# A change to a kernel

A Trainium2 kernel in Tile for eight cores. Each change is traced through the code before it is run; then its result is given, and at the end why.

## The inputs

From the reference program:

~~~python
kernel_name = 'mk_prb_d1_jaxref_r8_4fb7e9'
~~~

The reference program's inputs, by name, type and shape, before any split over the cores:

~~~text
L0_attn_x: bfloat16 [1, 2048, 128]
L0_attn_w_qkv: bfloat16 [3072, 128]
L0_attn_w_fproj: bfloat16 [64, 32]
L0_attn_b_fproj: bfloat16 [64]
L0_attn_w_out: bfloat16 [128, 1024]
L0_attn_b_out: bfloat16 [128]
L0_ffn_w_router: bfloat16 [8, 128]
L0_ffn_w_gate: bfloat16 [256, 128]
L0_ffn_w_down: bfloat16 [8, 128, 256]
~~~

## The kernel

This version passes the check below. Parts that the changes do not touch are left out, as marked.

~~~python
import numpy as np
import ml_dtypes
from concourse import mybir
import concourse.bass as bass
from concourse.libnrt import PhysicalAddress
from concourse.replica_groups import get_dma_mask_from_physical, logical_to_physical_core_id
F = mybir.ActivationFunctionType
A = mybir.AluOpType
AX = mybir.AxisListType
BF = mybir.dt.bfloat16
F32 = mybir.dt.float32
N = 2048
D = 128
NT = 16
HD = 64
NE = 8
# ... lines 17 to 21 left out
def _tables():
# ... lines 23 to 28 left out
    cs = np.stack([np.tile(cos, (2, 1)), np.tile(sin, (2, 1))], axis=1)
# ... lines 30 to 32 left out
    ident = np.eye(128)
    tri = np.triu(np.ones((128, 128)), 1)
    return cs.astype(bf), four.astype(bf), np.concatenate([ident, tri], axis=1).astype(bf)
def _peers(arm):
    first = arm.logical - arm.logical % 8
    phys = [logical_to_physical_core_id(first + r, arm.node_id_4) for r in range(8)]
    return arm.logical % 8, arm.pa.phys, phys
def kernel(tc, ins, outs):
# ... lines 41 to 57 left out
    with (
        tc.sbuf_pool(name="const", bufs=1) as cp,
        tc.sbuf_pool(name="work", bufs=2) as wk,
        tc.psum_pool(name="ps", bufs=2) as ps,
# ... lines 62 to 72 stand in the diff
        cm = cp.tile([128, 256], BF, name="cm")
        ident = cm[:, 0:128]
        tri = cm[:, 128:256]
        wqk = cp.tile([128, 3, D], BF, name="wqk")
        cs = cp.tile([128, 2, N], BF, name="cs")
# ... lines 78 to 83 left out
        wds = cp.tile([128, NE, 256], BF, name="wds")
# ... lines 85 to 117 left out
        vaug = cp.tile([128, NT, 2, 65], BF, name="vaug")
# ... lines 119 to 123 left out
        xn = cp.tile([128, 9, D], BF, name="xn")
        xnT = cp.tile([128, N], BF, name="xnT")
        fenc = cp.tile([128, N], BF, name="fenc")
        qT = cp.tile([128, N], BF, name="qT")
        kT = cp.tile([128, N], BF, name="kT")
        recvA = cp.tile([128, 8, 256], BF, name="recvA")
        recvB = cp.tile([128, 8, 544], BF, name="recvB")
# ... lines 131 to 133 left out
        base = cp.tile([128, 2, D], F32, name="base")
        woT = cp.tile([128, 8, D], BF, name="woT")
# ... lines 136 to 139 left out
        wdT = cp.tile([128, 2, NE, D], BF, name="wdT")
# ... lines 141 to 144 left out
        warm = cp.tile([128, 512], BF, name="warm")
# ... lines 146 to 155 left out
        def head_weights(tw):
            nc.scalar.copy(wT[:, 0:3, :], tw[:, 0:384].rearrange("p (j d) -> p j d", j=3))
            src = tw[:, 0:256].rearrange("p (g i two) -> p g i two", g=4, two=2)
            dst = wT[:, 3:5, :].rearrange("p j (h two i) -> p (j h) two i", h=2, two=2)
            nc.scalar.mul(dst[:, :, 0, :], src[:, :, :, 1], -1.0)
            nc.scalar.copy(dst[:, :, 1, :], src[:, :, :, 0])
        def rs(i0, i1):
            sl = slice(i0, i1)
# ... lines 164 to 166 left out
        def norm(i, eng):
            eng.tensor_scalar(
                xn[:, i, :], xt[:, i, :], mv[:, i, 0:1], rstd[:, i : i + 1], op0=A.subtract, op1=A.mult
            )
        def xtr_mm(dst, c):
            for j in range(4):
                nc.tensor.transpose(dst[:, 128 * j : 128 * j + 128], xn[:, 4 * c + j, :], ident)
        def fe_mm(dst, c):
            nc.tensor.matmul(dst, wft[:], four[:, 512 * c : 512 * c + 512], start=True, stop=True)
# ... lines 176 to 188 stand in the diff
            for j in range(4):
                i = 4 * c + j
                nc.tensor.matmul(
                    dst[:, 128 * j : 128 * j + 128], xnT[:, 128 * i : 128 * i + 128], wT[:, 2, :], start=True, stop=True
                )
        v_done = set()
# ... lines 195 to 206 stand in the diff
                acc = ep.tile([128, NT, D], F32, name="acc")
                w3 = ep.tile([128, 3, D], BF, name="w3")
                qt = ep.tile([128, 128], BF, name="qt")
                wor = ep.tile([128, 128], BF, name="wor")
                fo = ep.tile([128, NT, D], BF, name="fo")
                pe = ep.tile([128, 2, 1024], BF, name="pe")
                pT = ep.tile([128, NT, 128], BF, name="pT")
                on = ep.tile([128, 2, 64], BF, name="on")
                oT = ep.tile([128, 128], BF, name="oTx")
                sm = ep.tile([128, 8], F32, name="sm")
                ht = ep.tile([128, 2, 128], BF, name="ht")
                eg = ep.tile([128, 2, 128], F32, name="eg")
                ye = ep.tile([128, NE, D], F32, name="yx")
                nc.sync.dma_start(out=xa[:], in_=xv)
                with tc.For_i(0, NT, 1) as i:
                    row = bass.ds(i, 1)
                    nc.vector.tensor_copy(qt[:], xnT[:, bass.ds(i * 128, 128)])
                    ph = S[0][:, 0, 0:256].rearrange("p (a t) -> p a t", a=2)
# ... lines 225 to 248 left out
                with tc.For_i(0, 8, 1) as r:
                    nc.sync.dma_start(
                        out=w3[:],
                        in_=wqkv[:, :].rearrange("(j o) d -> o j d", j=3)[bass.ds(r * 128, 128), :, :],
                    )
                    tw = S[2][:].bitcast(BF)[:, 0, :]
                    for j in range(3):
# ... lines 256 to 266 stand in the diff
                        for h in range(2):
                            hs = slice(64 * h, 64 * h + 64)
                            for c in range(4):
                                nc.tensor.matmul(
                                    S[c // 2][:, c % 2, :], qt[hs, :], kT[hs, 512 * c : 512 * c + 512],
# ... lines 272 to 279 left out
                            for k in range(2):
                                nc.scalar.activation(
                                    pe[:, k, :], S[k][:].rearrange("p a b -> p (a b)"), F.Exp,
                                    bias=sm[:, 3:4], scale=0.125, accum_out=sm[:, 4 + k : 5 + k],
                                )
                            tp = S[2][:].bitcast(BF).rearrange("p a b -> p (a b)")
                            for t in range(NT):
                                nc.tensor.transpose(
                                    tp[:, 128 * t : 128 * t + 128], pe[:, t // 8, 128 * (t % 8) : 128 * (t % 8) + 128], ident
                                )
# ... lines 290 to 309 stand in the diff
            ) as cc,
            tc.manual_schedule(engines={PE, ACT, DVE, POOL}),
        ):
            sem_a, sem_r, sem_b, sem_x = cc.sems[0], cc.sems[1], cc.sems[2:5], cc.sems[5]
            def warmup(dst, n):
                for _ in range(n):
                    nc.tensor.matmul(dst, warm[:, 0:128], warm[:], start=True, stop=True)
            def bn(i):
                nc.vector.bn_stats(st[:, i, :], xt[:, i, :])
            def ag(i):
# ... lines 320 to 326 stand in the diff
                ag(i)
# ... lines 328 to 341 stand in the diff
            xtr_mm(tx, 0)
            bn(7)
            bn(8)
            nc.vector.tensor_copy(xnT[:, 0:512], tx[:, 0:512])
            for i in range(4, 9):
                ag(i)
# ... lines 348 to 432 stand in the diff
                    in0=ov[:, :, :, 0:64],
                    in1=rec.unsqueeze(3).to_broadcast([128, 2, n, 64]),
                    op=A.mult,
                )
                return on
            def guard(i0, n):
                rec = recall[:, i0 : i0 + n, :]
                ge = wk.tile([128, n, 2], F32, name=f"ge{n}")
                nc.vector.tensor_scalar(ge[:], rec, 1.0 / SAFE, None, op0=A.is_ge)
                nc.vector.scalar_tensor_tensor(
                    out=flags[:, i0 : i0 + n, :], in0=rec, scalar=SAFE, in1=ge[:], op0=A.is_le, op1=A.mult
# ... lines 444 to 504 stand in the diff
                            pp[:, 128 * u : 128 * u + 128],
                            recvA[:, r, 128 * u : 128 * u + 128],
                            woT[:, r, :],
# ... lines 508 to 513 left out
                for arm in tc.SwitchCoreId([POOL]):
                    me, here, phys = _peers(arm)
                    if me == 0:
                        nc.gpsimd.tensor_copy(resall[:, 0, :, :], res[:])
                        inc = sum(get_dma_mask_from_physical(phys[r], here).bit_count() for r in range(1, 8))
                        cc.wait_inc(sem_r, inc, acquire=[resall[:]])
                    else:
                        pa = PhysicalAddress.from_phys(phys[0], node_id=arm.node_id_4)
                        cc.remote_dma(
                            resall[:, me, :, :],
                            res[:],
                            remote_sem=sem_r,
                            pid=pa.pnc,
                            routing_id=pa.rid,
                            dma_engine_mask=get_dma_mask_from_physical(here, phys[0]),
                        )
                nc.sync.dma_start(out=ov_out[:, 0:12, :], in_=resall[:, 0:6, :, :].rearrange("p r j d -> p (r j) d"))
# ... lines 531 to 537 stand in the diff
                            pp[:, 128 * u : 128 * u + 128],
                            recvB[:, r, c0 + 128 * u : c0 + 128 * u + 128],
                            woT[:, r, :],
# ... lines 541 to 543 left out
                fo = wk.tile([128, n, D], BF, name=f"fo{n}")
                nc.vector.tensor_tensor(
                    out=fo[:],
                    in0=pp[:, 0 : 128 * n].rearrange("p (u d) -> p u d", u=n),
                    in1=resall[:].rearrange("p r j d -> p (r j) d")[:, i0 : i0 + n, :],
                    op=A.add,
                )
# ... lines 551 to 557 stand in the diff
                nc.vector.tensor_copy(wrT[:], tr[:, 0:8])
                nc.vector.tensor_copy(wgT[:], tr[:, 128:384])
            lg = cp.tile([128, NT, NE], F32, name="lg")
            mx = [cp.tile([128, NT], F32, name=f"m{k}") for k in range(2)]
            sel = cp.tile([128, NT, NE], BF, name="sel")
            eqs = [cp.tile([128, NT, NE], BF, name=f"eq{k}") for k in range(2)]
            rank = cp.tile([128, NE], BF, name="rank")
            for e in range(NE):
                nc.gpsimd.memset(rank[:, e : e + 1], float(NE - e))
            lg2 = cp.tile([128, NT, NE], F32, name="lg2")
            fmx = [cp.tile([128, NT], BF, name=f"fm{k}") for k in range(2)]
            def first_max(k, cur):
                eq, bc = eqs[k], [128, NT, NE]
                tt(eq[:], cur[:], mx[k][:].unsqueeze(2).to_broadcast(bc), A.is_ge)
                tt(eq[:], eq[:], rank[:].unsqueeze(1).to_broadcast(bc), A.mult)
# ... lines 573 to 579 stand in the diff
                    )
                nc.vector.tensor_copy(lg[:], pl[:, 0:128].rearrange("p (i e) -> p i e", e=NE))
            def r_first():
                nc.vector.tensor_reduce(mx[0][:], lg[:], axis=AX.X, op=A.max)
                tt(lgE[:], lg[:], mx[0][:].unsqueeze(2).to_broadcast([128, NT, NE]), A.subtract)
                first_max(0, lg)
            def r_second():
# ... lines 587 to 592 left out
            def r_sum():
                nc.gpsimd.tensor_tensor(out=sel[:], in0=eqs[0][:], in1=eqs[1][:], op=A.add)
                inc = cp.tile([128, NT, NE], BF, name="inc")
                nc.gpsimd.memset(inc[:, 0, :], 0.0)
                for i in range(1, NT):
                    nc.gpsimd.tensor_tensor(out=inc[:, i, :], in0=inc[:, i - 1, :], in1=sel[:, i - 1, :], op=A.add)
                tot = cp.tile([128, NE], BF, name="tot")
                nc.gpsimd.tensor_tensor(out=tot[:], in0=inc[:, NT - 1, :], in1=sel[:, NT - 1, :], op=A.add)
# ... lines 601 to 607 stand in the diff
                posn = cp.tile([128, NT, NE], F32, name="posn")
                nc.vector.tensor_tensor(
                    out=posn[:], in0=inc[:], in1=room[:].unsqueeze(1).to_broadcast([128, NT, NE]), op=A.add
                )
                nc.vector.scalar_tensor_tensor(
                    out=posn[:], in0=posn[:], scalar=float(CAP), in1=sel[:], op0=A.is_lt, op1=A.mult
# ... lines 614 to 623 left out
                nc.vector.tensor_tensor(
                    out=comb[:], in0=comb[:], in1=ksum[:].unsqueeze(2).to_broadcast([128, NT, NE]), op=A.mult
                )
            def f_wd(g):
# ... lines 628 to 636 stand in the diff
            sg = cp.tile([128, 512], F32, name="sg")
            hs = cp.tile([128, 512], F32, name="hs")
# ... lines 639 to 645 stand in the diff
                    )
# ... lines 647 to 654 stand in the diff
                    nc.vector.tensor_scalar(sg[:], sg[:], 1.0, None, op0=A.add)
                nc.vector.reciprocal(sg[:, sl], sg[:, sl])
                nc.gpsimd.tensor_tensor(
                    out=hT[:].rearrange("p a t -> p (a t)")[:, sl], in0=hs[:, sl], in1=sg[:, sl], op=A.mult
                )
            def f_own():
                nc.vector.tensor_copy(xo[:], xnT[:, bass.ds(vpid * 256, 256)])
# ... lines 662 to 828 stand in the diff
            nc.vector.tensor_reduce(low[:], pg[0:1, 0, 0:256], axis=AX.X, op=A.min)
            nc.vector.tensor_scalar(bad[:], low[:], 127.5, None, op0=A.is_lt)
        unsafe = nc.values_load(bad[0:1, 0:1], min_val=0, max_val=1)
        with tc.If(unsafe > 0):
            exact()
~~~

## The check

Each version is built for the chip and then run in the instruction-level simulator with its race detector on. The run must end, and the outputs must be finite and agree with the reference within bounds. A version can fail by a data race, a semaphore race, a deadlock, NaN or inf, wrong values, a read of memory that it has not written, or a refusal by the build. The simulator fills memory that was never written with NaN and refuses most reads of bytes that still belong to an earlier tile. Tile gives a tile its slot at its first write; tiles of one tag take their slots in the order in which the code first writes them, while other ready work may be reordered; a deadlock over slots is found when the kernel is built.

## Change 1, to the kernel above

~~~diff
--- before.py
+++ after.py
@@ -62,11 +62,11 @@
     ):
         nc.scalar.preload_act_table_set("natural_log_exp_and_others")
         S = [ps.tile([128, 2, 512], F32, tag=f"s{k}", bufs=1, name=f"s{k}") for k in range(3)]
-        O = ps.tile([128, 2, 512], F32, tag="o", bufs=1, name="o")
-        pick = [0]
+        O = ps.tile([128, 512], F32, tag="o", bufs=1, name="o")
+        X = ps.tile([128, 512], F32, tag="x", bufs=1, name="x")
+        bank = [X[:]]
         def slot(dt=F32):
-            t = S[pick[0]]
-            return t if dt == F32 else t[:].bitcast(dt)
+            return bank[0] if dt == F32 else bank[0].bitcast(dt)
         xt = cp.tile([128, 9, D], BF, name="xt")
         xb = cp.tile([128, 2, D], BF, name="xb")
         xv = x[0, :, :].rearrange("(p i) d -> p i d", i=NT)
@@ -176,13 +176,15 @@
         def proj(ps_ap, j, sl):
             nc.tensor.matmul(ps_ap, wT[:, j, :], xnT[:, sl], start=True, stop=True)
         def rope_u(c, j, dst):
-            sl = slice(512 * c, 512 * c + 512)
+            sl = slice(256 * c, 256 * c + 256)
             pa = slot()
-            proj(pa[:, 0, :], j, sl)
-            proj(pa[:, 1, :], 3 + j, sl)
-            t1 = wk.tile([128, 2, 512], BF, name="t1")
-            nc.vector.tensor_tensor(out=t1[:], in0=pa[:], in1=cs[:, :, sl], op=A.mult)
-            t3 = wk.tile([128, 512], BF, name="t3")
+            proj(pa[:, 0:256], j, sl)
+            proj(pa[:, 256:512], 3 + j, sl)
+            t1 = wk.tile([128, 2, 256], BF, name="t1")
+            nc.vector.tensor_tensor(
+                out=t1[:], in0=pa.rearrange("p (a c) -> p a c", a=2), in1=cs[:, :, sl], op=A.mult
+            )
+            t3 = wk.tile([128, 256], BF, name="t3")
             nc.vector.tensor_tensor(out=t3[:], in0=t1[:, 0, :], in1=fenc[:, sl], op=A.add)
             nc.vector.tensor_tensor(out=dst[:, sl], in0=t3[:], in1=t1[:, 1, :], op=A.add)
         def v_mm(dst, c):
@@ -195,12 +197,10 @@
         def v_out(src, c, copy):
             v_done.add(c)
             copy(vaug[:, 4 * c : 4 * c + 4, :, 0:64], src.rearrange("p (i h d) -> p i h d", i=4, h=2))
-        def vproj(*cs_):
+        def vproj(c):
             pv = slot()
-            for k, c in enumerate(cs_):
-                v_mm(pv[:, k, :], c)
-            for k, c in enumerate(cs_):
-                v_out(pv[:, k, :], c, nc.vector.tensor_copy)
+            v_mm(pv, c)
+            v_out(pv, c, nc.vector.tensor_copy)
         def exact():
             with tc.sbuf_pool(name="exact", bufs=1) as ep:
                 xa = ep.tile([128, NT, D], BF, name="xa")
@@ -256,11 +256,11 @@
                         nc.tensor.transpose(tw[:, 128 * j : 128 * j + 128], w3[:, j, :], ident)
                     head_weights(tw)
                     nc.vector.tensor_copy(wor[:], woT[:, bass.ds(r, 1), :].rearrange("p o d -> p (o d)"))
+                    bank[0] = X[:]
+                    for c in range(8):
+                        for j, dst in ((0, qT), (1, kT)):
+                            rope_u(c, j, dst)
                     for c in range(4):
-                        for j, dst in ((0, qT), (1, kT)):
-                            pick[0] = j
-                            rope_u(c, j, dst)
-                        pick[0] = 2
                         vproj(c)
                     with tc.For_i(0, N, 128) as q:
                         nc.vector.tensor_copy(qt[:], qT[:, bass.ds(q, 128)])
@@ -290,20 +290,21 @@
                             nc.vector.tensor_copy(pT[:].rearrange("p t q -> p (t q)"), tp)
                             for t in range(NT):
                                 nc.tensor.matmul(
-                                    O[:, 0, 0:64], pT[:, t, :], vaug[:, t, h, 0:64], start=(t == 0), stop=(t == NT - 1)
+                                    O[:, 0:64], pT[:, t, :], vaug[:, t, h, 0:64], start=(t == 0), stop=(t == NT - 1)
                                 )
                             nc.vector.tensor_tensor(out=sm[:, 6:7], in0=sm[:, 4:5], in1=sm[:, 5:6], op=A.add)
                             nc.vector.reciprocal(sm[:, 7:8], sm[:, 6:7])
-                            nc.vector.tensor_scalar(on[:, h, :], O[:, 0, 0:64], sm[:, 7:8], None, op0=A.mult)
+                            nc.vector.tensor_scalar(on[:, h, :], O[:, 0:64], sm[:, 7:8], None, op0=A.mult)
                         to = S[2][:].bitcast(BF)[:, 0, 0:128]
                         nc.tensor.transpose(to, on[:].rearrange("p h d -> p (h d)"), ident)
                         nc.vector.tensor_copy(oT[:], to)
-                        nc.tensor.matmul(O[:, 1, 0:128], oT[:], wor[:], start=True, stop=True)
+                        nc.tensor.matmul(X[:, 0:128], oT[:], wor[:], start=True, stop=True)
                         row = acc[:].rearrange("p i d -> p (i d)")[:, bass.ds(q, 128)]
-                        nc.vector.tensor_tensor(out=row, in0=row, in1=O[:, 1, 0:128], op=A.add)
+                        nc.vector.tensor_tensor(out=row, in0=row, in1=X[:, 0:128], op=A.add)
                 nc.vector.tensor_copy(fo[:], acc[:])
                 nc.sync.dma_start(out=out[0, :, :].rearrange("(p i) d -> p i d", i=NT), in_=fo[:])
-        BLOCKS = [(0, 4), (4, 4), (8, 4), (12, 2), (14, 1), (15, 1)]
+        BLOCKS = [(0, 3), (3, 3), (6, 3), (9, 3), (12, 2), (14, 1), (15, 1)]
+        NB = len(BLOCKS)
         with (
             tc.collective(
                 replica_groups=[list(range(8))], shared_outs=[recvA[:], recvB[:], resall[:], xnT[:, 1024:2048]], sems=6
@@ -320,7 +321,7 @@
                 nc.vector.bn_aggr(mv[:, i, :], st[:, i, :])
             def tt(out, in0, in1, op):
                 nc.vector.tensor_tensor(out=out, in0=in0, in1=in1, op=op)
-            warmup(O[:, 0, :], 8)
+            warmup(O[:], 8)
             for i in range(4):
                 bn(i)
             for i in range(4):
@@ -328,14 +329,13 @@
             rs(0, 4)
             for i in range(4, 7):
                 bn(i)
-            tw = slot(BF)[:, 0, :]
-            pick[0] = 1
-            x1 = slot(BF)
+            tw = S[0][:].bitcast(BF)[:, 0, :]
+            x1 = S[1][:].bitcast(BF)
             tx, tf = x1[:, 0, :], x1[:, 1, :]
             for j in range(3):
                 nc.tensor.transpose(tw[:, 128 * j : 128 * j + 128], wqk[:, j, :], ident)
             nc.tensor.transpose(tf[0:32, 0:64], wfs[:], ident[0:64, 0:64])
-            warmup(O[:, 0, :], 1)
+            warmup(O[:], 1)
             for i in range(4):
                 norm(i, nc.vector)
             head_weights(tw)
@@ -348,85 +348,94 @@
             for r in range(2):
                 nc.vector.tensor_copy(wft[0:32, 64 * r : 64 * r + 64], tf[0:32, 0:64])
             rs(4, 9)
-            pick[0] = 2
-            pb = slot()
-            pick[0] = 0
-            pa = slot()
+            pb = S[2]
+            pa = S[0]
             proj(pa[:, 0, :], 0, slice(0, 512))
             proj(pb[:, 0, :], 3, slice(0, 512))
             proj(pa[:, 1, :], 1, slice(0, 512))
             proj(pb[:, 1, :], 4, slice(0, 512))
-            fe_mm(O[:, 0, :], 0)
-            v_mm(O[:, 1, :], 0)
-            pick[0] = 1
-            x1 = slot()
+            fe_mm(O[:], 0)
+            v_mm(X[:], 0)
+            x1 = S[1]
             warmup(x1[:, 1, :], 4)
             qb = wk.tile([128, 512], BF, name="qb", bufs=1)
             kb = wk.tile([128, 512], BF, name="kb", bufs=1)
             nc.scalar.copy(qb[:], pb[:, 0, :])
             nc.scalar.copy(kb[:], pb[:, 1, :])
-            nc.scalar.copy(fenc[:, 0:512], O[:, 0, :])
-            v_out(O[:, 1, :], 0, nc.scalar.copy)
+            nc.scalar.copy(fenc[:, 0:512], O[:])
+            v_out(X[:], 0, nc.scalar.copy)
+            fe_mm(O[:], 1)
+            nc.scalar.copy(fenc[:, 512:1024], O[:])
             for i in range(6, 9):
                 norm(i, nc.gpsimd)
             c1, c2, c3 = (cp.tile([128, 512], BF, name=f"c{k}") for k in range(3))
             d1, d2, d3 = (cp.tile([128, 512], BF, name=f"d{k}") for k in range(3))
-            ka, kz = slice(0, 128), slice(128, 512)
-            tt(c1[:], pa[:, 0, :], cs[:, 0, 0:512], A.mult)
+            qa, qz, ka, kz = slice(0, 384), slice(384, 512), slice(0, 256), slice(256, 512)
+            tt(c1[:, qa], pa[:, 0, qa], cs[:, 0, qa], A.mult)
             tt(d1[:, ka], pa[:, 1, ka], cs[:, 0, ka], A.mult)
             for i in range(4, 6):
                 norm(i, nc.vector)
-            tt(c2[:], qb[:], cs[:, 1, 0:512], A.mult)
+            tt(c2[:, qa], qb[:, qa], cs[:, 1, qa], A.mult)
             tt(d2[:, ka], kb[:, ka], cs[:, 1, ka], A.mult)
-            tt(c3[:], c1[:], c2[:], A.add)
+            tt(c3[:, qa], c1[:, qa], c2[:, qa], A.add)
             tt(d3[:, ka], d1[:, ka], d2[:, ka], A.add)
-            tt(qT[:, 0:512], c3[:], fenc[:, 0:512], A.add)
+            tt(qT[:, qa], c3[:, qa], fenc[:, qa], A.add)
             tt(kT[:, ka], d3[:, ka], fenc[:, ka], A.add)
             tt(d1[:, kz], pa[:, 1, kz], cs[:, 0, kz], A.mult)
+            tt(c1[:, qz], pa[:, 0, qz], cs[:, 0, qz], A.mult)
             tx = x1[:].bitcast(BF)[:, 0, :]
             xtr_mm(tx, 1)
             nc.vector.tensor_copy(xnT[:, 512:1024], tx[:, 0:512])
             tt(d2[:, kz], kb[:, kz], cs[:, 1, kz], A.mult)
             tt(d3[:, kz], d1[:, kz], d2[:, kz], A.add)
             tt(kT[:, kz], d3[:, kz], fenc[:, kz], A.add)
-            def qk(b, t):
+            def rest_of_q():
+                tt(c2[:, qz], qb[:, qz], cs[:, 1, qz], A.mult)
+                tt(c3[:, qz], c1[:, qz], c2[:, qz], A.add)
+                tt(qT[:, qz], c3[:, qz], fenc[:, qz], A.add)
+            def pieces(n, t):
+                at, out = 0, []
+                while at < 4:
+                    kt, u = divmod(4 * t + at, n)
+                    m = min(n - u, 4 - at)
+                    out.append((at, kt, u, m))
+                    at += m
+                return out
+            def qk(j):
+                b, t = steps[j]
                 i0, n = BLOCKS[b]
-                k = 4 // n
-                s = slot()
-                for j in range(k):
+                s = S[(j + 2) % 3]
+                for c, kt, u, m in pieces(n, t):
                     for h in range(2):
-                        kt = k * t + j
                         nc.tensor.matmul(
-                            s[:, h, 128 * n * j : 128 * n * (j + 1)],
+                            s[:, h, 128 * c : 128 * (c + m)],
                             kT[64 * h : 64 * h + 64, 128 * kt : 128 * kt + 128],
-                            qT[64 * h : 64 * h + 64, 128 * i0 : 128 * (i0 + n)],
+                            qT[64 * h : 64 * h + 64, 128 * (i0 + u) : 128 * (i0 + u + m)],
                             start=True,
                             stop=True,
                         )
-                p = wk.tile([128, 2, 512], BF, name="p", bufs=14)
+                p = wk.tile([128, 2, 512], BF, name="p", bufs=16)
                 nc.scalar.activation(p[:], s[:], F.Exp, scale=0.125)
                 return p
-            def av(o, b, p, t):
+            def av(b, p, t):
                 i0, n = BLOCKS[b]
-                k = 4 // n
-                for j in range(k):
-                    kt = k * t + j
+                for c, kt, u0, m in pieces(n, t):
                     for h in range(2):
-                        for u in range(n):
-                            c = (j * n + u) * 128
+                        for u in range(u0, u0 + m):
+                            cc0 = 128 * (c + u - u0)
                             nc.tensor.matmul(
-                                o[:, h, 65 * u : 65 * u + 65],
-                                p[:, h, c : c + 128],
+                                O[:, 65 * (h * n + u) : 65 * (h * n + u) + 65],
+                                p[:, h, cc0 : cc0 + 128],
                                 vaug[:, kt, h, :],
-                                start=(kt == 0 and u == 0),
+                                start=(kt == 0 and u == 0 and h == 0),
                                 stop=(kt == NT - 1),
                                 skip_group_check=True,
                             )
-            def finish_dve(b, o):
+            def finish_dve(b):
                 i0, n = BLOCKS[b]
                 rec = recall[:, i0 : i0 + n, :].rearrange("p u h -> p h u")
                 on = wk.tile([128, n, 2, 64], BF, name=f"on{n}")
-                ov = o[:, :, 0 : 65 * n].rearrange("p h (u e) -> p h u e", e=65)
+                ov = O[:, 0 : 130 * n].rearrange("p (h u e) -> p h u e", h=2, e=65)
                 nc.vector.reciprocal(rec, ov[:, :, :, 64])
                 nc.vector.tensor_tensor(
                     out=on[:].rearrange("p u h d -> p h u d"),
@@ -444,61 +453,69 @@
                 )
             def finish_pe(b, on):
                 i0, n = BLOCKS[b]
-                to = slot(BF)[:, 0, :]
+                to = slot(BF)
                 for u in range(n):
                     nc.tensor.transpose(
                         to[:, 128 * u : 128 * u + 128], on[:, u, :, :].rearrange("p h d -> p (h d)"), ident
                     )
-                if b < 3:
-                    oT = wk.tile([128, 512], BF, name="oT")
+                if b < 4:
+                    oT = wk.tile([128, 384], BF, name="oT")
                     dst = oT[:]
                 else:
                     c0 = 128 * (i0 - 12)
                     dst = recvB[:, 0, c0 : c0 + 128 * n]
-                if b == len(BLOCKS) - 1:
+                if b == NB - 1:
                     guard(i0, n)
                 nc.vector.tensor_copy(dst, to[:, 0 : 128 * n])
-                if b == len(BLOCKS) - 2:
+                if b == NB - 2:
                     guard(0, i0 + n)
                 for arm in tc.SwitchCoreId([POOL]):
                     me, here, phys = _peers(arm)
-                    if b < 3:
-                        for half in range(2):
-                            to_r = 2 * b + half
+                    if b < 4:
+                        runs = {}
+                        for u in range(n):
+                            runs.setdefault((i0 + u) // 2, []).append(u)
+                        for to_r, us in runs.items():
+                            c0 = 128 * ((i0 + us[0]) % 2)
+                            src = oT[:, 128 * us[0] : 128 * us[-1] + 128]
+                            dst = recvA[:, me, c0 : c0 + 128 * len(us)]
                             if to_r == me:
-                                nc.gpsimd.tensor_copy(recvA[:, me, :], oT[:, 256 * half : 256 * half + 256])
-                                inc = sum(
-                                    get_dma_mask_from_physical(phys[r], here).bit_count() for r in range(8) if r != me
-                                )
-                                cc.wait_inc(sem_a, inc, acquire=[recvA[:]])
+                                nc.gpsimd.tensor_copy(dst, src)
+                                if us[-1] + i0 == 2 * me + 1:
+                                    inc = sum(
+                                        get_dma_mask_from_physical(phys[r], here).bit_count()
+                                        for r in range(8)
+                                        if r != me
+                                    )
+                                    cc.wait_inc(sem_a, inc * (1 if len(us) == 2 else 2), acquire=[recvA[:]])
                             else:
                                 pa = PhysicalAddress.from_phys(phys[to_r], node_id=arm.node_id_4)
                                 cc.remote_dma(
-                                    recvA[:, me, :],
-                                    oT[:, 256 * half : 256 * half + 256],
+                                    dst,
+                                    src,
                                     remote_sem=sem_a,
                                     pid=pa.pnc,
                                     routing_id=pa.rid,
                                     dma_engine_mask=get_dma_mask_from_physical(here, phys[to_r]),
                                 )
                     elif me == 0:
-                        c1 = 544 if b == len(BLOCKS) - 1 else c0 + 128 * n
+                        c1 = 544 if b == NB - 1 else c0 + 128 * n
                         inc = sum(get_dma_mask_from_physical(phys[r], here).bit_count() for r in range(1, 8))
-                        cc.wait_inc(sem_b[b - 3], inc, acquire=[recvB[:, :, c0:c1]])
+                        cc.wait_inc(sem_b[b - 4], inc, acquire=[recvB[:, :, c0:c1]])
                     else:
-                        c1 = 544 if b == len(BLOCKS) - 1 else c0 + 128 * n
+                        c1 = 544 if b == NB - 1 else c0 + 128 * n
                         pa = PhysicalAddress.from_phys(phys[0], node_id=arm.node_id_4)
                         cc.remote_dma(
                             recvB[:, me, c0:c1],
                             recvB[:, 0, c0:c1],
-                            remote_sem=sem_b[b - 3],
+                            remote_sem=sem_b[b - 4],
                             pid=pa.pnc,
                             routing_id=pa.rid,
                             dma_engine_mask=get_dma_mask_from_physical(here, phys[0]),
                         )
             ov_out = out[0, :, :].rearrange("(p i) d -> p i d", i=NT)
             def project_own():
-                pp = slot()[:, 0, :]
+                pp = slot()
                 for u in range(2):
                     for r in range(8):
                         nc.tensor.matmul(
@@ -531,7 +548,7 @@
             def project(b):
                 i0, n = BLOCKS[b]
                 c0 = 128 * (i0 - 12)
-                pp = slot()[:, 0, :]
+                pp = slot()
                 for u in range(n):
                     for r in range(8):
                         nc.tensor.matmul(
@@ -551,7 +568,7 @@
                 nc.sync.dma_start(out=ov_out[:, i0 : i0 + n, :], in_=fo[:])
             rt = {}
             def r_weights():
-                tr = slot(BF)[:, 0, :]
+                tr = slot(BF)
                 nc.tensor.transpose(tr[:, 0:8], wrs[:], ident[0:8, 0:8])
                 for a in range(2):
                     nc.tensor.transpose(tr[:, 128 + 128 * a : 256 + 128 * a], wgs[:, a, :], ident)
@@ -573,7 +590,7 @@
                 nc.vector.tensor_reduce(fmx[k][:], eq[:], axis=AX.X, op=A.max)
                 tt(eq[:], eq[:], fmx[k][:].unsqueeze(2).to_broadcast(bc), A.is_equal)
             def r_logits():
-                pl = slot()[:, 0, :]
+                pl = slot()
                 for i in range(NT):
                     nc.tensor.matmul(
                         pl[:, 8 * i : 8 * i + 8], xnT[:, 128 * i : 128 * i + 128], wrT[:], start=True, stop=True
@@ -601,7 +618,7 @@
                 rt["v"] = (tot, inc, sel)
             def r_place():
                 tot, inc, sel = rt["v"]
-                pq = slot()[:, 0, :]
+                pq = slot()
                 nc.tensor.matmul(pq[:, 0:8], tri, tot[:], start=True, stop=True)
                 room = cp.tile([128, NE], F32, name="room")
                 nc.vector.tensor_copy(room[:], pq[:, 0:8])
@@ -628,9 +645,9 @@
                 td = slot(BF)
                 for k in range(8):
                     a, e = k % 2, 4 * g + k // 2
-                    nc.tensor.transpose(td[:, 0, 128 * k : 128 * k + 128], wds[:, e, 128 * a : 128 * a + 128], ident)
+                    nc.tensor.transpose(td[:, 128 * k : 128 * k + 128], wds[:, e, 128 * a : 128 * a + 128], ident)
                 nc.vector.tensor_copy(
-                    wdT[:, :, 4 * g : 4 * g + 4, :], td[:, 0, :].rearrange("p (e a d) -> p a e d", a=2, d=128)
+                    wdT[:, :, 4 * g : 4 * g + 4, :], td.rearrange("p (e a d) -> p a e d", a=2, d=128)
                 )
             hT = cp.tile([128, 2, 256], BF, name="hT")
             co = cp.tile([128, 2, NE], F32, name="co")
@@ -639,7 +656,7 @@
             xo = cp.tile([128, 256], BF, name="xo")
             hid = []
             def f_hidden():
-                ph = slot()[:, 0, :]
+                ph = slot()
                 for a in range(2):
                     nc.tensor.matmul(
                         ph[:, 256 * a : 256 * a + 256], wgT[:, 128 * a : 128 * a + 128], xo[:], start=True, stop=True
@@ -647,8 +664,8 @@
                 hid.append(ph)
             def f_exp():
                 ph = hid[0]
-                nc.scalar.activation(sg[:], ph[:], F.Exp, scale=-1.0)
-                nc.vector.tensor_copy(hs[:], ph[:])
+                nc.scalar.activation(sg[:], ph, F.Exp, scale=-1.0)
+                nc.vector.tensor_copy(hs[:], ph)
             def f_silu(k):
                 sl = slice(128 * k, 128 * k + 128)
                 if k == 0:
@@ -662,167 +679,204 @@
                 nc.gpsimd.tensor_tensor(
                     out=base[:], in0=xb[:], in1=bo[:].unsqueeze(1).to_broadcast([128, 2, D]), op=A.add
                 )
-            def f_down(j):
-                if j == 0:
+            ye = [cp.tile([128, NE, D], F32, name=f"ye{j}") for j in range(2)]
+            def f_down(j, g):
+                if j == 0 and g == 0:
                     nc.vector.tensor_copy(co[:], comb[:, bass.ds(vpid * 2, 2), :])
                 py = slot()
-                for g in range(2):
-                    for a in range(2):
-                        nc.tensor.matmul(
-                            py[:, g, :],
-                            hT[:, a, 128 * j : 128 * j + 128],
-                            wdT[:, a, 4 * g : 4 * g + 4, :].rearrange("p e d -> p (e d)"),
-                            start=(a == 0),
-                            stop=(a == 1),
-                        )
-                ye = cp.tile([128, NE, D], F32, name=f"ye{j}")
+                for a in range(2):
+                    nc.tensor.matmul(
+                        py,
+                        hT[:, a, 128 * j : 128 * j + 128],
+                        wdT[:, a, 4 * g : 4 * g + 4, :].rearrange("p e d -> p (e d)"),
+                        start=(a == 0),
+                        stop=(a == 1),
+                    )
+                y = ye[j]
                 nc.vector.tensor_tensor(
-                    out=ye[:],
-                    in0=py[:].rearrange("p g (e d) -> p (g e) d", d=D),
-                    in1=co[:, j, :].unsqueeze(2).to_broadcast([128, NE, D]),
+                    out=y[:, 4 * g : 4 * g + 4, :],
+                    in0=py.rearrange("p (e d) -> p e d", d=D),
+                    in1=co[:, j, 4 * g : 4 * g + 4].unsqueeze(2).to_broadcast([128, 4, D]),
                     op=A.mult,
                 )
-                for n in (4, 2, 1):
-                    nc.gpsimd.tensor_tensor(out=ye[:, 0:n, :], in0=ye[:, 0:n, :], in1=ye[:, n : 2 * n, :], op=A.add)
-                nc.gpsimd.tensor_tensor(out=base[:, j, :], in0=base[:, j, :], in1=ye[:, 0, :], op=A.add)
+                if g == 1:
+                    for n in (4, 2, 1):
+                        nc.gpsimd.tensor_tensor(out=y[:, 0:n, :], in0=y[:, 0:n, :], in1=y[:, n : 2 * n, :], op=A.add)
+                    nc.gpsimd.tensor_tensor(out=base[:, j, :], in0=base[:, j, :], in1=y[:, 0, :], op=A.add)
             def wo():
-                tq = slot(BF)[:, 0, :]
+                tq = slot(BF)
                 for r in range(8):
                     nc.tensor.transpose(tq[:, 128 * r : 128 * r + 128], wos[:, r, :], ident)
-                nc.vector.tensor_copy(woT[:].rearrange("p r d -> p (r d)"), tq[:])
-            def fe_late():
+                nc.vector.tensor_copy(woT[:].rearrange("p r d -> p (r d)"), tq)
+            def fe_late(c):
                 pf = slot()
-                for k in range(2):
-                    fe_mm(pf[:, k, :], 2 + k)
-                nc.vector.tensor_copy(fenc[:, 1024:2048], pf[:].rearrange("p k c -> p (k c)"))
+                fe_mm(pf, c)
+                nc.vector.tensor_copy(fenc[:, 512 * c : 512 * c + 512], pf)
             mine = cp.tile([128, 128], BF, name="mine")
             def share():
-                pv = slot()
-                tm = pv[:].bitcast(BF)
-                v_mm(pv[:, 0, :], 1)
-                nc.tensor.transpose(tm[:, 1, 0:128], xn[:, 8, :], ident)
-                nc.vector.tensor_copy(mine[:], tm[:, 1, 0:128])
-                v_out(pv[:, 0, :], 1, nc.vector.tensor_copy)
+                tm = slot(BF)
+                nc.tensor.transpose(tm[:, 0:128], xn[:, 8, :], ident)
+                nc.vector.tensor_copy(mine[:], tm[:, 0:128])
                 every = xnT[:, 1024:2048].rearrange("p (r f) -> p r f", r=8)
                 n = cc.remote_dma_broadcast_einops(every, mine[:], remote_sem=sem_x, repeat="R p f -> S p R f")
                 cc.wait_inc(sem_x, n, acquire=[xnT[:, 1024:2048]])
-            steps = [(b, t) for h in range(2) for b in range(2) for t in range(8 * h, 8 * h + 8)]
-            steps += [(b, t) for b in range(2, len(BLOCKS)) for t in range(4 * BLOCKS[b][1])]
+            steps = [(b, t) for h in range(2) for b in range(2) for t in range(6 * h, 6 * h + 6)]
+            steps += [(b, t) for b in range(2, NB) for t in range(4 * BLOCKS[b][1])]
             where = {s: k for k, s in enumerate(steps)}
             av_order = sorted(steps)
             NS = len(steps)
-            aux = []
-            free = {}
-            def at(w, f):
-                free.setdefault(w, []).append(f)
-            def ax(w, f, hold=2, cost=0.53, then=()):
-                aux.append((w, f, hold, cost, then))
-            def rope_ax(w, c, j, dst):
-                ax(w, lambda: rope_u(c, j, dst))
-            rope_ax(0, 1, 0, qT)
-            ax(2, share, 2, 0.4)
-            ax(4, fe_late)
-            rope_ax(8, 2, 1, kT)
-            ax(10, lambda: vproj(2, 3))
-            ax(12, r_weights, 2, 0.15, ((1, f_own),))
-            rope_ax(14, 3, 1, kT)
-            ax(16, r_logits, 2, 0.5, ((1, r_first), (3, r_second), (5, r_sum)))
-            ax(18, f_hidden, 4, 0.3, ((1, f_exp), *((d, lambda k=k: f_silu(k)) for k, d in enumerate((3, 4, 10, 11)))))
-            rope_ax(20, 2, 0, qT)
-            ax(22, lambda: f_wd(0))
-            ax(24, lambda: f_wd(1))
-            ax(30, r_place, 2, 0.1)
-            rope_ax(36, 3, 0, qT)
-            ax(38, wo)
-            ax(40, lambda: f_down(0), 4, 1.05)
-            ax(44, lambda: f_down(1), 4, 1.05)
-            ax(55, project_own)
-            o_of, p_of, fins = {}, {}, []
-            state = {"qk": 0, "av": 0, "hold": 0}
-            free_at = [0, 1, 0]
-            def claim(g, until):
-                k = min(range(3), key=lambda k: free_at[k])
-                if free_at[k] > g:
-                    return False
-                pick[0] = k
-                free_at[k] = until
-                return True
-            def do_qk(g, force):
-                j = state["qk"]
-                if not claim(1000 if force else g, j + 1):
-                    return False
-                p_of[steps[j]] = qk(*steps[j])
-                state["qk"] = j + 1
-                return True
-            def filler():
-                for h in range(2):
-                    nc.tensor.matmul(
-                        O[:, h, 260:512], warm[:, 0:128], warm[:, 0:252], start=False, stop=True, skip_group_check=True
+            tm = {}
+            LAT = 220
+            pe, act, dve, xfree, ofree = 0, 0, 1500, 0, 0
+            mode = 0
+            end = []
+            p_of = {}
+            n_av = 0
+            units, chains = [], []
+            def ux(f, cost, evac, more=0, ready=lambda: 0, sets=None, then=None, gives=None):
+                units.append((f, cost, evac, more, ready, sets, then, gives))
+            def ch(f, cost, ready, sets=None, lat=0):
+                chains.append((f, cost, ready, sets, lat))
+            def ev(*names, lat=0):
+                return lambda: max(tm.get(n, 10**9) for n in names) + lat
+            def rope_x(c, j, dst, *ready):
+                ux(lambda: rope_u(c, j, dst), 270, 600, 650, ev(*ready) if ready else (lambda: 0), gives=(j, c))
+            rope_x(2, 1, kT)
+            rope_x(3, 1, kT)
+            ux(share, 66, 140, ready=lambda: 1000, sets=("share", 0))
+            have = {(0, 0), (1, 0), (1, 1)}
+            rope_x(2, 0, qT)
+            ux(lambda: vproj(1), 270, 600)
+            ux(lambda: fe_late(2), 270, 600)
+            ux(lambda: fe_late(3), 270, 600)
+            tm["x"] = 8500
+            rope_x(4, 1, kT, "x")
+            rope_x(5, 1, kT, "x")
+            ux(lambda: vproj(2), 270, 600, ready=ev("x"))
+            rope_x(6, 1, kT, "x")
+            rope_x(7, 1, kT, "x")
+            ux(lambda: vproj(3), 270, 600, ready=ev("x"))
+            ux(r_weights, 200, 500, sets=("rw", 0))
+            rope_x(3, 0, qT)
+            rope_x(4, 0, qT, "x")
+            ux(r_logits, 530, 200, ready=ev("x", "rw"), sets=("lg", 0))
+            ch(r_first, 1500, ev("lg"), "first")
+            ch(r_second, 1900, ev("first"), "second")
+            ch(r_sum, 0, ev("second"), "sum", 5500)
+            ch(f_own, 250, ev("x"), "own")
+            ux(f_hidden, 270, 600, ready=ev("own", "rw"), sets=("hid", 0), then=f_exp)
+            ch(lambda: f_silu(0), 1350, ev("hid"))
+            for k in range(1, 4):
+                ch(lambda k=k: f_silu(k), 870, ev("hid"), f"silu{k}", 700)
+            rope_x(5, 0, qT, "x")
+            ux(r_place, 30, 100, 2200, ready=ev("sum"), sets=("place", 0))
+            ux(lambda: f_wd(0), 530, 600, sets=("wd0", 0))
+            ux(lambda: f_wd(1), 530, 600, sets=("wd1", 0))
+            rope_x(6, 0, qT, "x")
+            rope_x(7, 0, qT, "x")
+            ux(wo, 530, 600, sets=("wo", 0))
+            for j in range(2):
+                for g in range(2):
+                    ux(lambda j=j, g=g: f_down(j, g), 530, 600, 80, ready=ev("place", "silu3", "wd0", "wd1"),
+                       sets=("down", 4500))
+            ux(project_own, 530, 400, ready=ev("down", "fin3", "wo"))
+            bank[0] = X[:]
+            log = []
+            def on_pe(cost, scores, at=0):
+                nonlocal pe, mode
+                pe = max(pe, at) + cost + (110 if mode != scores else 0)
+                mode = scores
+            def do_qk():
+                nonlocal act
+                j = len(end)
+                b, t = steps[j]
+                need = {(1, kt // 2) for _, kt, _, _ in pieces(BLOCKS[b][1], t)}
+                need |= {(0, (BLOCKS[b][0] + u + k) // 2) for _, _, u, m in pieces(BLOCKS[b][1], t) for k in range(m)}
+                if b == 0:
+                    need.discard((0, 1))
+                elif (0, 1) not in have:
+                    have.add((0, 1))
+                    rest_of_q()
+                while not need <= have:
+                    do_unit(next(k for k, u in enumerate(units) if u[7] in need - have))
+                on_pe(265, 1, end[j - 3] + LAT if j > 2 else 0)
+                p_of[steps[j]] = qk(j)
+                act = max(act, pe + LAT) + 904
+                end.append(act)
+            def av_ready():
+                if n_av == NS:
+                    return 10**9
+                b, t = s = av_order[n_av]
+                if where[s] >= len(end) or any(kt // 4 not in v_done for _, kt, _, _ in pieces(BLOCKS[b][1], t)):
+                    return 10**9
+                return max(end[where[s]] + LAT, ofree if t == 0 else 0)
+            def do_av():
+                nonlocal n_av, dve, ofree
+                b, t = s = av_order[n_av]
+                on_pe(265, 0)
+                av(b, p_of.pop(s), t)
+                n_av += 1
+                if t == 4 * BLOCKS[b][1] - 1:
+                    on = finish_dve(b)
+                    dve = max(dve, pe + LAT) + 750
+                    ofree = dve + LAT
+                    units.insert(
+                        0, (lambda: finish_pe(b, on), 30 * 3, 350, 0, lambda at=ofree: at, (f"fin{b}", 3000), None, f"F{b}")
                     )
-            def do_av(g):
-                b, t = s = av_order[state["av"]]
-                if t == 0:
-                    o_of[b] = O
-                av(o_of[b], b, p_of.pop(s), t)
-                state["av"] += 1
-                if t == 4 * BLOCKS[b][1] - 1:
-                    on = finish_dve(b, o_of[b])
-                    fins.append((g + 2, lambda b=b, on=on: finish_pe(b, on), 2, 0.27, ()))
-                    state["hold"] = g + 2
-            def av_ok(g):
-                if state["av"] >= NS:
-                    return False
-                s = av_order[state["av"]]
-                return where[s] < g and (s[0] > 2 or s[1] // 4 in v_done) and not (s[1] == 0 and g < state["hold"])
-            fe_mm(O[:, 0, :], 1)
-            nc.scalar.copy(fenc[:, 512:1024], O[:, 0, :])
-            pick[0] = 2
-            p_of[steps[0]] = qk(*steps[0])
-            pick[0] = 0
-            rope_u(1, 1, kT)
-            pick[0] = 1
-            p_of[steps[1]] = qk(*steps[1])
-            state["qk"] = 2
-            free_at[:] = [2, 2, 1]
-            for g in range(0, NS, 2):
-                while state["qk"] <= g + 2 and state["qk"] < NS:
-                    do_qk(g, True)
-                due = [q for q in (fins, aux) if q and q[0][0] <= g]
-                left = 1.07
-                unit = None
-                if due and claim(g + 1, g + 1 + due[0][0][2]):
-                    unit = due[0].pop(0)
-                    left -= unit[3]
-                def run(unit):
-                    unit[1]()
-                    for dw, f in unit[4]:
-                        at(g + dw, f)
-                first = state["av"] < NS and av_order[state["av"]][1] == 0
-                if unit and first:
-                    run(unit)
-                n = 0
-                while left > 0.25 and av_ok(g + 1):
-                    do_av(g + 1)
-                    left -= 0.265
-                    n += 1
-                if unit and not first:
-                    run(unit)
-                if n == 0 and not unit and g > 2:
-                    filler()
-                print("AV", g, state["av"], bool(unit))
-                for k in (g, g + 1):
-                    for f in free.pop(k, ()):
-                        f()
-            assert not aux, len(aux)
-            while state["av"] < NS:
-                do_av(NS)
-                while fins:
-                    pick[0] = (pick[0] + 1) % 3
-                    fins.pop(0)[1]()
-            for b in range(3, 6):
-                pick[0] = (pick[0] + 1) % 3
+            def do_unit(k):
+                nonlocal dve, xfree, act
+                f, cost, evac, more, ready, sets, then, gives = units.pop(k)
+                f()
+                have.add(gives)
+                on_pe(cost, 0)
+                if then is f_exp:
+                    act = max(act, pe + LAT) + 478
+                    then()
+                    dve = max(dve, act + LAT)
+                dve = max(dve, pe + LAT) + evac
+                xfree = dve + LAT
+                dve += more
+                if sets:
+                    tm[sets[0]] = dve + LAT + sets[1]
+            def do_chain(k):
+                nonlocal dve
+                f, cost, ready, sets, lat = chains.pop(k)
+                f()
+                dve = max(dve, pe) + cost
+                if sets:
+                    tm[sets] = dve + lat
+            while len(end) < NS:
+                do_qk()
+                if len(end) < NS and len(end) > 1:
+                    do_qk()
+                due = end[-1] - LAT - 2 * 265
+                while True:
+                    for k, c in enumerate(chains):
+                        left = 99 if n_av == NS else 4 * BLOCKS[av_order[n_av][0]][1] - av_order[n_av][1]
+                        if c[2]() <= pe and dve <= pe + 100 and (left > 3 or c[1] == 0):
+                            do_chain(k)
+                            break
+                    k = next((k for k, u in enumerate(units) if u[4]() <= pe), None)
+                    fits = pe + 110 < due
+                    if fits and k is not None and xfree <= pe + 50 and dve <= pe + 700 and pe + units[k][1] < due + 150:
+                        log.append(("X", len(end), units[k][7] or units[k][0].__code__.co_names[:1], units[k][0].__name__, pe, dve))
+                        do_unit(k)
+                    elif pe + 265 < due + 50 and av_ready() <= pe + 50:
+                        do_av()
+                    elif pe + 400 < due:
+                        pe += 100
+                    else:
+                        break
+            while n_av < NS or units:
+                if n_av < NS:
+                    do_av()
+                while units:
+                    do_unit(0)
+            print(*log, sep="\n")
+            for b in range(4, NB):
+                bank[0] = S[(b + 1) % 3][:, 0, :]
                 project(b)
-            pg = S[(pick[0] + 1) % 3]
+            pg = S[1]
             nc.tensor.matmul(pg[0:1, 0, 0:256], ones[:], recvB[:, :, 512:544], start=True, stop=True)
             low = cp.tile([1, 1], F32, name="low")
             bad = cp.tile([1, 1], mybir.dt.int32, name="bad")
~~~

### Trace

1. The hunks in order.
   - Tiles: `O` shrinks to one bank, `X` is a new one-bank tile, and `slot` returns `bank[0]`.
   - `rope_u` works on 256 columns; `vproj` takes one chunk.
   - `exact()`: `bank[0] = X[:]`, 8 rope trips, and the output matmul in `X`.
   - `BLOCKS` has 7 entries, `NB` is 7.
   - Prologue: `S[0..2]` named directly, `fe_mm(O[:], 1)` moved up, q columns 384:512 deferred to `rest_of_q`.
   - `pieces`, `qk`, `av`: four 128-column slices per step; `p` has 16 bufs; `av` packs both heads in `O`.
   - `finish_pe`: sends per `runs`, a `sem_a` count of one or two, `sem_b[b - 4]`.
   - Helpers move to one bank; `ye` is hoisted; `f_down` splits by `g`; `share` loses its v part.
   - A modelled-time scheduler replaces the fixed one; the tail uses `S[(b + 1) % 3]`.

2. PSUM space: three `S` tiles of two banks make 6, plus `O` and `X`, 8 in all. SBUF: `p` grows 4 KiB; `t1`, `t3`, `oT` and the widest `on` shrink by about 4 KiB together. Net growth is negligible.

3. Is the packed `av` group sound in one bank? For n=3, columns are `65 * (h * n + u)`, ending at 390; the `O[:, 0 : 130 * n]` read covers exactly that. `start=(kt == 0 and u == 0 and h == 0)` is the first matmul issued of the block: t=0 yields (at 0, kt 0, u 0, m 3), h=0, u=0. The Trainium skill's PSUM page says such a start clears the bank's bits, and later writes to clear columns overwrite, provided groups use disjoint columns. They do. For n=1, t=0 gives kt 0,1,2,3 and one start. No other group enters `O` inside a block, since the filler is gone. Closed.

4. `pieces(3, t)`: t=0 gives kt 0 (3 slices), kt 1 (1). t=5 covers flat 20..23: kt 6 u=2 m=1, kt 7 m=3. t=11 covers 44..47: kt 14 u=2, kt 15. Twelve steps cover 48 slices. `qk` and `av` use the same layout, as `cc0 = 128 * (c + u - u0)` matches column `128 * c`. Each head writes its own bank of `s`, so the two row tiles never share a bank.

5. Prologue. `qk(0)` writes `S[2]` after the ACT copies into `qb`, `kb`. `qk(1)` writes `S[0]`; the last reads of `pa` are `d1[:, kz]` and `c1[:, qz]`, issued earlier. Block 0 needs q columns 0:384, written by `qT[:, qa]`. `rest_of_q` runs at the first b=1 step, from `c1`, `qb` and `fenc`, all written. Closed.

6. Does the scheduler ever emit a reader before its writer? Trips by hand:
   - j0: pe 375, end 1499. j1, j2: end 2403, 3307; rope k2 runs, one av.
   - j3; j4 forces rope k3; avs 1 and 2; `share` at pe 4020.
   - j5; j6 forces rope q2 after `rest_of_q`. end 6923.
   - j7, j8: `vproj(1)`, then avs 3, 4, 5.
   - j9, j10: `fe_late(2)` at pe 8261.
   - j11; j12 (kt 8, 9) needs (1,4) and forces rope k4 ahead of `fe_late(3)`.

7. Does that forced rope read unwritten `fenc`? `rope_u(4, 1)` reads columns 1024:1280. `fe_late(2)` wrote 1024:1536, and `share` filled `xnT[:, 1024:2048]`. `fe_late(3)` then goes at pe 11161, before j13. Columns 1536 up are needed first by c=6, forced at j15. The margin is real, though the code does not enforce it. All of this is Python arithmetic at trace time, so hardware timing cannot change it.

8. Does the `p` ring of 16 deadlock? No line bounds `len(end) - n_av`.
   - After j14: 15 written, 6 consumed, 9 live.
   - j15 and j16 force ropes k6, k7: 11 live. `vproj(2)`, held back by `xfree`, went out after j14, and av 6 follows: 10 live.
   - j17, j18: 12 live, then avs 7, 8, `vproj(3)` and av 9: 9 live.
   - j19, j20: 11 live, av 10, `r_weights`, av 11: 9 live.
   - j21, j22: 11 live, rope q3, three avs of block 1: 8 live.
   The peak is 12. Even if slot j always took the slot of j-16, exp 22 would wait for av (1,0), issued before qk 25, the first PE work that needs exp 22. No cycle in these trips.

9. Later trips: each pair leaves about 1060 of modelled PE time. A 530 unit leaves room for two avs, a 270 unit for nearly three, and `xfree` allows about one such unit per pair. The backlog stays level apart from short stalls on `ofree`. About 21 µs of work fits 23 µs. The remainder to the end is not expected to reach 16.

10. Can a chain starve, so that `f_down` is forced before `f_silu` in the final loop? Chains need `dve <= pe + 100`. A rope unit puts dve about 1470 past the pe at its start; the avs and next two scores pass that, and chains are checked before units. DVE chain cost is about 7600 over some 40 µs. The silu chains share one ready time and stay in order. `project_own` waits for `fin3` and follows every `f_down` in the list. Expected to drain.

11. `sem_a` counts. Block 0: i 0, 1 to rank 0, i 2 to rank 1. Block 1: i 3 to rank 1 at c0=128, i 4, 5 to rank 2. Blocks 2 and 3: rank 3 whole, rank 4 split as 8 and 9, rank 5 whole. Rank 1 waits when `us[-1] + i0 == 3`, with len 1, for `inc * 2`; seven senders sent two DMAs each. Rank 0 has len 2 and waits `inc`. Every wait is for the full total, so no partial DMA completion can satisfy it. Ranks 6 and 7 receive nothing, as in the old blocks 0 to 2; what fills their `recvA` is in lines left out.

12. `sem_b[b - 4]` takes 0, 1, 2 for b=4, 5, 6, with columns 0:256, 256:384, 384:544. `guard(0, 15)` is in `finish_pe(5)` and `guard(15, 1)` precedes the last send. Closed.

13. Single-bank helpers: eight bf16 transposes of 128 columns fill 2 KiB exactly; `py` is 512 fp32; `pa.rearrange` gives [128, 2, 256] against `cs[:, :, sl]`, with one PSUM input. `f_down` with g=0 then g=1 writes both halves of `ye[j]` before the Pool adds. Local `tm` in `share` shadows the dict harmlessly. `log` reads `__code__` of plain functions only.

14. Tail: `project(4..6)` use `S[2]`, `S[0]`, `S[1]`; `pg = S[1]` overwrites after `fo` has read it, an ordinary tracked dependency. `exact()` resets `bank[0]`, and its 8 trips cover 2048 columns.

15. Forecast: no fault closes. The riskiest access is the forced `rope_u(4, 1, kT)` read of `fenc`, closed by `fe_late(2)` emitted two pairs earlier. Next is the unbounded `p` backlog, peaking at 12 of 16 in the traced trips. The residual doubt is in the later trips and the unseen lines.

Verdict before the run: it passes the check (chance of passing: 80 in 100).

### Result

The version passed the check.

## Why change 1 passed

A near version read memory that it had not written, or went out of bounds:

~~~text
concourse.bass_interp.WorkerFailure: Worker process crashed during simulation: 1 (exit code 1), 2 (exit code 1), 3 (exit code 1), 4 (exit code 1), 5 (exit code 1), 6 (exit code 1), 7 (exit code 1), 8 (exit code 1)
Worker 1 raised RuntimeError: Attempt to read data for sbuf tensor kT_157 (id: 30) accessed memory that's uninitialized
(The other workers' errors are in this exception's `raised`, and on stderr.)
~~~

From that version to this one (the hunks that bear on the fault; 2 others are left out):

~~~diff
--- before.py
+++ after.py
@@ -734,6 +734,6 @@
             n_av = 0
             units, chains = [], []
-            def ux(f, cost, evac, more=0, ready=lambda: 0, sets=None, then=None):
-                units.append((f, cost, evac, more, ready, sets, then))
+            def ux(f, cost, evac, more=0, ready=lambda: 0, sets=None, then=None, gives=None):
+                units.append((f, cost, evac, more, ready, sets, then, gives))
             def ch(f, cost, ready, sets=None, lat=0):
                 chains.append((f, cost, ready, sets, lat))
@@ -741,9 +741,9 @@
                 return lambda: max(tm.get(n, 10**9) for n in names) + lat
             def rope_x(c, j, dst, *ready):
-                ux(lambda: rope_u(c, j, dst), 270, 600, 650, ev(*ready) if ready else (lambda: 0))
+                ux(lambda: rope_u(c, j, dst), 270, 600, 650, ev(*ready) if ready else (lambda: 0), gives=(j, c))
             rope_x(2, 1, kT)
             rope_x(3, 1, kT)
             ux(share, 66, 140, ready=lambda: 1000, sets=("share", 0))
-            ch(rest_of_q, 700, lambda: 0)
+            have = {(0, 0), (1, 0), (1, 1)}
             rope_x(2, 0, qT)
             ux(lambda: vproj(1), 270, 600)
@@ -790,4 +790,14 @@
                 nonlocal act
                 j = len(end)
+                b, t = steps[j]
+                need = {(1, kt // 2) for _, kt, _, _ in pieces(BLOCKS[b][1], t)}
+                need |= {(0, (BLOCKS[b][0] + u + k) // 2) for _, _, u, m in pieces(BLOCKS[b][1], t) for k in range(m)}
+                if b == 0:
+                    need.discard((0, 1))
+                elif (0, 1) not in have:
+                    have.add((0, 1))
+                    rest_of_q()
+                while not need <= have:
+                    do_unit(next(k for k, u in enumerate(units) if u[7] in need - have))
                 on_pe(265, 1, end[j - 3] + LAT if j > 2 else 0)
                 p_of[steps[j]] = qk(j)
@@ -812,10 +822,11 @@
                     ofree = dve + LAT
                     units.insert(
-                        0, (lambda: finish_pe(b, on), 30 * 3, 350, 0, lambda at=ofree: at, (f"fin{b}", 3000), None)
+                        0, (lambda: finish_pe(b, on), 30 * 3, 350, 0, lambda at=ofree: at, (f"fin{b}", 3000), None, f"F{b}")
                     )
             def do_unit(k):
                 nonlocal dve, xfree, act
-                f, cost, evac, more, ready, sets, then = units.pop(k)
+                f, cost, evac, more, ready, sets, then, gives = units.pop(k)
                 f()
+                have.add(gives)
                 on_pe(cost, 0)
                 if then is f_exp:
~~~

A score step may run only after the ropes that write its `kT` and `qT` columns. In this version the order of ropes comes from a modelled time line, so the easiest place to break is a score emitted before a rope. `do_qk` closes it: `need` collects `(1, kt // 2)` and the q chunks. `while not need <= have:` then runs the missing ropes through `do_unit`, and `rest_of_q()` is called at the first step with `b` above 0.

The near version had none of this. `on_pe` and `p_of[steps[j]] = qk(j)` followed directly, ropes went out only when the modelled budget allowed, and `rest_of_q` was a chain. Its run stopped with `accessed memory that's uninitialized` on `kT_157`. The message names the tensor, not the columns or the step. In the printed code only the score matmuls read `kT` outside `exact()`, so the reader was a score matmul on a chunk whose rope had not yet been emitted.

The rule comes from the message and the code: a dependency can be tracked only on a write already emitted, so a read traced first finds unwritten bytes if, as with `kT` here, nothing wrote them earlier. The guard covers `kT` and `qT` only. `fenc` and `xnT` for chunks 4 to 7 rest on the order of the `units` list and the modelled times, and the passing run shows that this order held. Nothing here was run on a chip.

The trace in hindsight. The forecast was right. Steps 6 and 7 decided it: they run the forced ropes by hand, yet never quote the `while not need <= have:` line that forces them.

Step 6: "j0: pe 375, end 1499". Recounted: 265 + 110 = 375; 375 + 220 + 904 = 1499; j1 and j2 give 2403 and 3307. Step 4's "t=5 covers flat 20..23" and step 11's counts hold against the code. Two modelled times are false, though the order they stand for is right. At j8 `on_pe` waits for `end[5] + LAT`, 6239, so `fe_late(2)` goes at pe 8319, not at step 6's 8261, and `fe_late(3)` at 11229, not at step 7's 11161. Step 10's 1470 counts from the pe at the end of the rope unit (220 + 600 + 650), not at its start. Step 15's "two pairs earlier" is one: `fe_late(2)` is emitted after j10 and the rope is forced at j12.

Steps 9 and 10 rested on an estimate for the later trips ("not expected to reach 16", "Expected to drain"). The pass settles that the ring did not deadlock and that no chain ran too late. Step 11 left ranks 6 and 7 to left-out lines.

To carry over. When a fixed emission order is replaced by one computed from modelled times, check for each reader that a line forces its writer out first, and list the buffers, such as `fenc` here, that only list order protects.
